# A change to a kernel

A Trainium2 kernel in raw Bass. Each change is traced through the code before it is run; then its result is given, and at the end why.

## The inputs

The reference program's inputs, by name, type and shape:

~~~text
x: float32 [128, 32, 256]
ctx_768: float32 [128, 257, 192]
L0_xattn_Wq: float32 [256, 512]
L0_xattn_Wk: float32 [192, 512]
L0_xattn_Wv: float32 [192, 512]
L0_xattn_Wo: float32 [512, 256]
L0_xattn_bo: float32 [256]
L0_attn_ln_g: float32 [256]
L0_attn_ln_b: float32 [256]
L0_attn_Wx: float32 [256, 256]
L0_attn_Ww: float32 [256, 256]
L0_attn_bw: float32 [256]
L0_attn_Wk: float32 [256, 256]
L0_attn_Wv: float32 [256, 256]
L0_attn_Wr: float32 [256, 256]
L0_attn_Wo: float32 [256, 256]
L0_ffn_U1: float32 [256, 64]
L0_ffn_V1: float32 [64, 1024]
L0_ffn_b1: float32 [1024]
L0_ffn_U2: float32 [1024, 64]
L0_ffn_V2: float32 [64, 256]
L0_ffn_b2: float32 [256]
~~~

## The kernel

This version passes the check below. Parts that the changes do not touch are left out, as marked.

~~~python
from contextlib import ExitStack
import concourse.bass as bass
import concourse.mybir as mybir
import numpy as np
F32 = mybir.dt.float32
F32R = mybir.dt.float32r
U8 = mybir.dt.uint8
ACT = mybir.ActivationFunctionType
ALU = mybir.AluOpType
AX = mybir.AxisListType
B, S, D = 128, 32, 256
L, C = 257, 192
H, DH = 8, 64
INNER = H * DH
F, R = 1024, 64
G = 8
NG = B // G
T = G * S
P = 128
LP = L + 1
LT = 2
SCALE = DH ** -0.5
EPS = 1e-5
A_MIN = 2.0 ** -25
BLK = 8
NB = S // BLK
RING = 3
BANKS = 4
PREP, HERE, POST, FFN, END = 1, 0, -1, -2, -3
FILL1 = [["Sq", "Qf", "WV"], ["O2"], [], ["Qa0"], [], ["Qa1", "H0"], ["Qb"], ["Sp", "H2"]]
FILL2 = [[], ["Y3", "Y1", "XT"], ["q0", "q2", "Y2", "XT2"], ["z", "q1", "XT3"], ["q3", "k", "Pf"], ["r"], ["v"],
         ["TP"]]
NEXT, OLD, OLDER = NG - 1, NG - 2, NG - 3
ENDING = {(NG, 0): [("Sq", OLD), ("WV", NEXT), ("Qf", OLDER)], (NG, 1): [("O2", OLD), ("Y3", OLDER), ("Y1", NEXT)],
          (NG, 2): [("Y2", OLD), ("XT2", NEXT)], (NG, 3): [("z", NEXT)], (NG, 4): [("k", NEXT), ("XT3", OLD)],
          (NG, 5): [("r", NEXT), ("Pf", OLD)], (NG, 6): [("v", NEXT), ("H0", OLD)],
          (NG, 7): [("H2", OLD), ("Qf", OLD), ("Sp", NEXT)],
          (NG + 1, 0): [("Sq", NEXT), ("Y3", OLD), ("O2", NEXT)], (NG + 1, 2): [("Y2", NEXT)],
          (NG + 1, 3): [("XT3", NEXT)], (NG + 1, 4): [("Pf", NEXT)], (NG + 1, 5): [("H0", NEXT)],
          (NG + 1, 7): [("H2", NEXT), ("Qf", NEXT), ("Y3", NEXT)]}
BEGINNING = {1: ["XT"], 2: ["q0", "q2", "q1", "q3"], 3: ["Qa0"], 5: ["Qa1"], 6: ["Qb"]}
BUSY = {("Y2", OLD): 4, ("XT2", NEXT): 5, ("H2", OLD): 2, ("Y3", OLD): 1, ("O2", NEXT): 3, ("Y2", NEXT): 9,
        ("XT3", NEXT): 1, ("Pf", NEXT): 1, ("H2", NEXT): 3, ("Qf", NEXT): 1}
TILES = {"WV": ["WV0", "WV1"]}
# ... lines 45 to 48 left out
SHIFT = {"XT": PREP, "TP": HERE}
# ... lines 50 to 54 left out
FIRST, LAST = -1, NG + 1
# ... lines 56 to 69 left out
def bank_table():
    table = {}
    for i in range(FIRST, LAST + 1):
        for b in range(G):
            for part in fills(i, b):
                for name, g in part:
                    for n in TILES.get(name, [name]):
                        k = len(table)
                        table[n, g] = (k % BANKS, k // BANKS + 1)
    return table
BANK = bank_table()
HATS = 9
DECAYS = 5
class Chain:
    def __init__(self, engine, sem):
        self.engine, self.sem, self.k = engine, sem, 0
    def sign(self, instruction):
        instruction.then_inc(self.sem, 1)
        self.k += 1
        return self.k
    def need(self, k):
        self.engine.wait_ge(self.sem, k)
    def link(self, instruction):
        self.need(self.sign(instruction))
def build(nc, a, out):
    with ExitStack() as ctx:
        def sb(name, shape, dt=F32):
            return ctx.enter_context(nc.sbuf_tensor(name, shape, dt))
        def ps(name, shape):
            return ctx.enter_context(nc.psum_tensor(name, shape, F32))
        def sem(name):
            return ctx.enter_context(nc.semaphore(name))
        wq_h, wq_l = (sb(n, [P, 2, INNER], F32R) for n in ("wq_h", "wq_l"))
        wk = sb("wk", [P, 4, C])
        wv_w = sb("wv", [P, 2, H, DH])
        wo_h, wo_l = (sb(n, [P, 4, D], F32R) for n in ("wo_h", "wo_l"))
        w2_h, w2_l = (sb(n, [P, 3, 2, D], F32R) for n in ("w2_h", "w2_l"))
        wz_h, wz_l = (sb(n, [P, 2, D], F32R) for n in ("wz_h", "wz_l"))
        wo2_h, wo2_l = (sb(n, [P, 2, D], F32R) for n in ("wo2_h", "wo2_l"))
        u1, u2 = sb("u1", [P, 2, 2 * R]), sb("u2", [P, 8, R])
        v1, v2 = sb("v1", [P, F]), sb("v2", [P, D])
        bo, b2 = sb("bo", [P, D]), sb("b2", [P, D])
        vecs = sb("vecs", [P, 14])
        ident = sb("ident", [P, P])
        mask = sb("mask", [P, P], U8)
        head = sb("head", [P, 2, 2, H])
        same = sb("same", [P, G])
        diag = sb("diag", [P, S])
        raw_t = [sb(f"raw_t{i}", [P, 2, LP]) for i in range(RING)]
        raw_n = [sb(f"raw_n{i}", [P, LT, C]) for i in range(RING)]
# ... lines 120 to 125 left out
        psp = sb("psp", [P, G, S])
# ... lines 127 to 136 left out
        xn1, xt2 = sb("xn1", [P, 2, D]), sb("xt2", [P, 2, T])
        xt2_h, xt2_l = (sb(n, [P, 2, T], F32R) for n in ("xt2_h", "xt2_l"))
        at, kt, rt_, vt = (sb(n, [P, 2, T]) for n in ("at", "kt", "rt", "vt"))
        su, inv = sb("su", [P, 2 * T]), sb("inv", [P, 2 * T])
        tot, itot, pr = sb("tot", [P, T // 2]), sb("itot", [P, T // 4]), sb("pr", [P, T // 4, 4])
        wb, cf = sb("wb", [P, T // 16, NB]), sb("cf", [P, T // 16, 9])
        ke, rhat = sb("ke", [P, 2 * T]), sb("rhat", [P, 2 * T])
        khat = sb("khat", [P, NB * (2 * T + BLK)])
        s2 = sb("s2", [P, 8, P])
        o2_h, o2_l = (sb(n, [P, 2, T], F32R) for n in ("o2_h", "o2_l"))
        xn2, xt3 = sb("xn2", [P, 2, D]), sb("xt3", [P, 2, T])
        pf, qf = sb("pf", [P, T]), sb("qf", [P, T])
        hid = sb("hid", [P, 8, T])
        ob = sb("ob", [P, 2, D])
        wxt_raw, ww_raw, tail_t = hid[:, 0:2], hid[:, 2:4], hid[:, 4].rearrange("p (c b) -> p c b", c=2)
        vt_all = hid[:, 5:7].rearrange("p c t -> p (c t)")
        raw_w = qk[1][:].rearrange("p b s -> p (b s)")
        w2_raw, wo_raw, wo2_raw = raw_w[:, 0:1536], raw_w[:, 1536:2560], raw_w[:, 2560:3072]
        wq_raw = khat[:, 0:1024]
        mask_raw, bw_raw = hid[:, 7, 0:P], hid[:, 7, P:P + 2]
        scores = ps("scores", [P, 2, 512])
        ptp = ps("ptp", [P, LT, 256])
        acc = ps("acc", [P, 2, 256])
        gb = [ps(f"gb{i}", [P, 2, 256]) for i in range(BANKS)]
        wq_in, wk_in, id_in, small_in, wb_in, x_in, xb_in, vsp_in, vt_out, out_done = (
            sem(n) for n in ("wq_in", "wk_in", "id_in", "small_in", "wb_in", "x_in", "xb_in", "vsp_in", "vt_out",
                             "out_done"))
        ctxt_in = [sem(f"ctxt_in{i}") for i in range(RING)]
        ctxn_in = [sem(f"ctxn_in{i}") for i in range(RING)]
        bank_filled = [sem(f"bank_filled{i}") for i in range(BANKS)]
        bank_drained = [sem(f"bank_drained{i}") for i in range(BANKS)]
        names = ("half_ready zeros_ready small_ready scores_ready nmax_ready exp_ready probs_ready pt_ready ptev_ready "
                 "acc_ready pc_ready ptm_ready var0_ready var1_ready var2_ready rstd0_ready rstd1_ready rstd2_ready xn0_ready xn1_ready xn2_ready xb_ready ob_ready "
                 "wq_ready weights_ready wz_h_ready xt1_h_ready xt2_h_ready xt2_l_ready o_h_ready o2_h_ready tanh_ready dec_ready hat_ready dve_chain").split()
        s = {n: sem(n) for n in names}
        x_v = a["x"].rearrange("(g t p) d -> g p t d", g=NG, p=P)
        out_v = out.rearrange("(g t p) d -> g p t d", g=NG, p=P)
        ctxt_v, ctxn_v = a["ctx_t"], a["ctx_n"]
        scratch = nc.dram_tensor("tail_values", [B, INNER], F32, kind="Internal").ap()
        SMALL = [(mask_raw, a["mask"]), (bw_raw, a["bw"]), (head[:], a["head"]), (same[:], a["same"]),
                 (diag[:], a["diag"]), (vecs[:, 0:2], a["ln_g"]), (vecs[:, 2:4], a["ln_b"]),
                 (vecs[:, 6:14], a["b1"])]
        WEIGHTS = [(wv_w[:], a["wv"]), (tail_t, a["ctx_tail"]), (bo[:], a["bo"]), (wo_raw, a["wo"].rearrange("p c d -> p (c d)")),
                   (wxt_raw, a["wxt"]), (ww_raw, a["ww"]), (w2_raw[:, 0:512], a["wk2"].rearrange("p c d -> p (c d)")), (w2_raw[:, 512:1024], a["wv2"].rearrange("p c d -> p (c d)")),
                   (w2_raw[:, 1024:1536], a["wr2"].rearrange("p c d -> p (c d)")), (wo2_raw, a["wo2"].rearrange("p c d -> p (c d)")), (u1[:], a["u1"]), (v1[:], a["v1"]),
                   (u2[:], a["u2"]), (v2[:], a["v2"]), (b2[:], a["b2"])]
        W_S, W_B = 16 * len(SMALL), 16 * len(WEIGHTS)
        block = ctx.enter_context(nc.Block())
        @block.sync
        def _(sp):
            def load_t(n):
                if n >= RING:
                    sp.wait_ge(s["scores_ready"], 2 * (n - RING + 1))
                sp.dma_start(raw_t[n % RING][:], ctxt_v[n]).then_inc(ctxt_in[n % RING], 16)
            def load_n(n):
                if n >= RING:
                    sp.wait_ge(s["acc_ready"], 3 * (n - RING + 1))
                sp.dma_start(raw_n[n % RING][:], ctxn_v[n]).then_inc(ctxn_in[n % RING], 16)
            def load_x(g):
                if g > 0:
                    sp.wait_ge(s["xn0_ready"], g)
                sp.dma_start(xin[:], x_v[g]).then_inc(x_in, 16)
            def load_xb(g):
                if g > 0:
                    bank, k = BANK["Y1", g - 1]
                    sp.wait_ge(bank_drained[bank], k)
                sp.dma_start(xb[:], x_v[g]).then_inc(xb_in, 16)
            def load_tail_values(g):
                if g == 0:
                    sp.wait_ge(s["zeros_ready"], 1)
                    sp.wait_ge(vt_out, 16)
                else:
                    bank, k = BANK["WV1", g - 1]
                    sp.wait_ge(bank_filled[bank], k)
                for h in range(H):
                    cols = slice(h * DH, (h + 1) * DH)
                    for half in range(2):
                        sp.dma_start(vsp[half * 64 + h:half * 64 + 64:H, cols], scratch[g * G:(g + 1) * G, cols])\
                            .then_inc(vsp_in, 16)
            def store(g):
                bank, k = BANK["Y3", g]
                sp.wait_ge(bank_drained[bank], k)
                sp.dma_start(out_v[g], ob[:]).then_inc(out_done, 16)
            load_x(0)
            sp.dma_start(ident[:], a["ident"]).then_inc(id_in, 16)
            sp.dma_start(wk[:], a["wk"]).then_inc(wk_in, 16)
            load_t(0)
# ... lines 224 to 230 left out
            for i in range(0, LAST + 2):
                for b in range(G):
# ... lines 233 to 241 left out
                    if n + RING < B:
                        load_t(n + RING)
                        load_n(n + RING)
            sp.wait_ge(out_done, 16 * NG)
        @block.tensor
        def _(pe):
            mm = nc.tensor.matmul
            def tile(name, g):
                bank, k = BANK[name, g]
                if k > 1:
                    pe.wait_ge(bank_drained[bank], k - 1)
                return gb[bank]
            def done(name, g, last):
                last.then_inc(bank_filled[BANK[name, g][0]], 1)
            def drained(name, g):
                bank, k = BANK[name, g]
                pe.wait_ge(bank_drained[bank], k)
            def terms(out_, factors):
                products = [(w, x) for (w_h, w_l), (x_h, x_l) in factors
                            for w, x in ((w_h, x_h), (w_l, x_h), (w_h, x_l))]
                for k, (w, x) in enumerate(products):
                    last = mm(out_, w, x, start=k == 0, stop=k == len(products) - 1)
                return last
            def turn(name, g):
                x_, ready = {"XT": (xn0, "xn0_ready"), "XT2": (xn1, "xn1_ready"), "XT3": (xn2, "xn2_ready")}[name]
                out_ = tile(name, g)
                pe.wait_ge(s[ready], g + 1)
                for t in range(2):
                    for c in range(2):
                        last = nc.tensor.transpose(out_[:, c, t * P:(t + 1) * P], x_[:, t, c * P:(c + 1) * P],
                                                   ident[:])
                done(name, g, last)
            def q(p, g):
                out_ = tile(f"q{p}", g)
                drained("XT", g)
                if g == 0 and p == 0:
                    pe.wait_ge(s["wq_ready"], 1)
                p_ = slice(p * P, (p + 1) * P)
                last = terms(out_[:, 0], [((wq_h[:, c, p_], wq_l[:, c, p_]), (xt1_h[:, c], xt1_l[:, c]))
                                          for c in range(2)])
                done(f"q{p}", g, last)
            def qk_wide(j, g):
                even, odd = tile(f"Qa{j}e", g), tile(f"Qa{j}o", g)
                drained(f"q{j}", g)
                drained(f"q{j + 2}", g)
                if g == 0 and j == 0:
                    pe.wait_ge(wk_in, 16)
                for k in range(2):
                    p = j + 2 * k
                    last_even = mm(even[:, k], wk[0:64, p, 0:P], qs[0:64, p], start=True, stop=True)
                    last_odd = mm(odd[:, k], wk[64:128, p, 0:P], qs[64:128, p], start=True, stop=True)
                done(f"Qa{j}e", g, last_even)
                done(f"Qa{j}o", g, last_odd)
            def qk_rest(g):
                even, odd = tile("Qbe", g), tile("Qbo", g)
                for j in range(2):
                    for k in range(2):
                        p, half = j + 2 * k, slice(64 * k, 64 * k + 64)
                        last_even = mm(even[half, j], wk[0:64, p, P:C], qs[0:64, p], start=True, stop=True)
                        last_odd = mm(odd[half, j], wk[64:128, p, P:C], qs[64:128, p], start=True, stop=True)
                done("Qbe", g, last_even)
                done("Qbo", g, last_odd)
# ... lines 304 to 317 left out
            def turn_probs(n):
                pe.wait_ge(s["probs_ready"], n + 1)
                if n > 0:
                    pe.wait_ge(s["ptev_ready"], n)
                for r in range(2):
                    for t in range(LT):
                        last = nc.tensor.transpose(ptp[:, t, r * P:(r + 1) * P],
                                                   probs[n % 2][:, r, t * P:(t + 1) * P], ident[:])
                last.then_inc(s["pt_ready"], 1)
# ... lines 327 to 340 left out
            def tail_values():
                out_ = tile("VT", 0)
                pe.wait_ge(wb_in, W_B)
                flat = out_[:].rearrange("p c t -> p (c t)")
                mm(flat, tail_t[:, 0], wv_w[:, 0].rearrange("p h d -> p (h d)"), start=True, stop=False)
                last = mm(flat, tail_t[0:64, 1], wv_w[0:64, 1].rearrange("p h d -> p (h d)"), start=False, stop=True)
                done("VT", 0, last)
            def wz_product():
                out_ = tile("WZ", 0)
                pe.wait_ge(wb_in, W_B)
                for i in range(2):
                    for j in range(2):
                        last = mm(out_[:, i], wxt_raw[:, j, i * P:(i + 1) * P], ww_raw[:, j], start=j == 0,
                                  stop=j == 1)
                done("WZ", 0, last)
            def turn_tails(g):
                out_ = tile("TP", g)
                pe.wait_ge(s["ptm_ready"], (g + 1) * G)
                for r in range(2):
                    last = mm(out_[:, 0, 0:S], ptm[g % 2][:, r].rearrange("p a b h -> p (a b h)"), diag[:],
                              start=r == 0, stop=r == 1)
                done("TP", g, last)
            def wv(g):
                out_ = [tile("WV0", g), tile("WV1", g)]
                pe.wait_ge(s["pc_ready"], (g + 1) * G)
                def head(h, w, x_, start=False, stop=False):
                    return mm(out_[h // 4][64 * (h % 2):64 * (h % 2) + 64, h % 4 // 2], w, x_, start=start, stop=stop)
# ... lines 368 to 370 left out
                drained("TP", g)
                pe.wait_ge(vsp_in, 256 * (g + 1))
                for i in range(2):
                    for h in pairs[i]:
# ... lines 375 to 382 left out
            def y1(g):
                out_ = tile("Y1", g)
                drained("WV1", g)
                if g == 0:
                    pe.wait_ge(s["weights_ready"], 1)
                for t in range(2):
                    t_ = slice(t * P, (t + 1) * P)
                    last = terms(out_[:, t], [((o_h[:, p, t_], o_l[:, p, t_]), (wo_h[:, p], wo_l[:, p]))
                                              for p in range(4)])
                done("Y1", g, last)
            def project(name, g):
                w_h, w_l = {"z": (wz_h, wz_l), "k": (w2_h[:, 0], w2_l[:, 0]), "r": (w2_h[:, 2], w2_l[:, 2])}[name]
                out_ = tile(name, g)
                if name == "z":
                    pe.wait_ge(s["xt2_l_ready"], g + 1)
                    if g == 0:
                        drained("WZ", 0)
                for o in range(2):
                    o_ = slice(o * P, (o + 1) * P)
                    last = terms(out_[:, o], [((w_h[:, c, o_], w_l[:, c, o_]), (xt2_h[:, c], xt2_l[:, c]))
                                              for c in range(2)])
                done(name, g, last)
            def v(g):
                out_ = tile("v", g)
                for t in range(2):
                    t_ = slice(t * P, (t + 1) * P)
                    last = terms(out_[:, t], [((xt2_h[:, c, t_], xt2_l[:, c, t_]), (w2_h[:, 1, c], w2_l[:, 1, c]))
                                              for c in range(2)])
                done("v", g, last)
            def s_tiles(c, g):
                even, odd = tile(f"S{2 * c}", g), tile(f"S{2 * c + 1}", g)
                pe.wait_ge(s["hat_ready"], HATS * (g + 1))
                for t in range(2):
                    t_ = slice(t * P, (t + 1) * P)
# ... lines 417 to 426 left out
            def o2_(g):
                out_ = tile("O2", g)
                drained("S3", g)
                drained("v", g)
                for j in range(8):
                    t, h = j // 4, j % 4
                    r0 = 64 * (h % 2)
                    last = mm(out_[r0:r0 + 64, h // 2, t * P:(t + 1) * P], vt[:, t, h * 64:(h + 1) * 64], s2[:, j],
                              start=True, stop=True)
                done("O2", g, last)
            def y2(g):
                out_ = tile("Y2", g)
                drained("O2", g)
                for t in range(2):
                    t_ = slice(t * P, (t + 1) * P)
                    last = terms(out_[:, t], [((o2_h[:, c, t_], o2_l[:, c, t_]), (wo2_h[:, c], wo2_l[:, c]))
                                              for c in range(2)])
                done("Y2", g, last)
            def pf_(g):
                out_ = tile("Pf", g)
                drained("XT3", g)
                for c in range(2):
                    last = mm(out_[:, 0], u1[:, c], xt3[:, c], start=c == 0, stop=c == 1)
                done("Pf", g, last)
            def hidden(i, g):
                even, odd = tile(f"H{i}", g), tile(f"H{i + 1}", g)
                drained("Pf", g)
                for c in range(2):
                    f = (2 * i + 2 * c) * P
                    last_even = mm(even[:, c], v1[0:64, f:f + P], pf[0:64], start=True, stop=True)
                    last_odd = mm(odd[:, c], v1[64:128, f + P:f + 2 * P], pf[64:128], start=True, stop=True)
                done(f"H{i}", g, last_even)
                done(f"H{i + 1}", g, last_odd)
            def qf_(g):
                out_ = tile("Qf", g)
                drained("H3", g)
                for c in range(8):
                    r0 = 64 * (c % 2)
                    last = mm(out_[r0:r0 + 64, 0], u2[:, c], hid[:, c], start=c < 2, stop=c > 5)
                done("Qf", g, last)
            def y3(g):
                out_ = tile("Y3", g)
                drained("Qf", g)
                for t in range(2):
                    last = mm(out_[:, t], qf[:, t * P:(t + 1) * P], v2[:], start=True, stop=True)
                done("Y3", g, last)
            steps = {"WV": wv, "Y1": y1, "v": v, "O2": o2_, "Y2": y2, "Pf": pf_, "Qf": qf_, "Y3": y3,
                     "TP": turn_tails, "VT": lambda g: tail_values(), "WZ": lambda g: wz_product()}
            for n in ("XT", "XT2", "XT3"):
                steps[n] = lambda g, n=n: turn(n, g)
            for n in "zkr":
                steps[n] = lambda g, n=n: project(n, g)
            for i in range(4):
                steps[f"q{i}"] = lambda g, i=i: q(i, g)
            steps["Sp"], steps["Sq"] = lambda g: s_tiles(0, g), lambda g: s_tiles(1, g)
            for j in range(2):
                steps[f"Qa{j}"] = lambda g, j=j: qk_wide(j, g)
            steps["Qb"] = qk_rest
            for i in (0, 2):
                steps[f"H{i}"] = lambda g, i=i: hidden(i, g)
            def stay_busy(count):
                pe.wait_ge(s["exp_ready"], 2 * B)
                for k in range(count):
                    mm(scores[:, 0, 0:256], ident[:], v1[:, 0:256], start=True, stop=True)
            pe.wait_ge(id_in, 16)
            for i in range(FIRST, LAST + 1):
                for b in range(G):
                    n = i * G + b
                    before, behind = fills(i, b)
                    if 0 <= n < B:
                        turn_probs(n)
                    if 0 <= n + 1 < B:
                        score(n + 1)
# ... lines 500 to 508 left out
        def _(act):
            go = nc.scalar.activation
            def wait_tile(name, g):
                bank, k = BANK[name, g]
                act.wait_ge(bank_filled[bank], k)
                return gb[bank]
            def drain(name, g, last):
                last.then_inc(bank_drained[BANK[name, g][0]], 1)
            def exps(n):
                act.wait_ge(s["nmax_ready"], n + 1)
                if n > 1:
                    act.wait_ge(s["ptm_ready"], n - 1)
                for r in range(2):
                    go(probs[n % 2][:, r, 0:L], scores[:, r, 0:L], ACT.Exp, bias=nmax[:, r:r + 1],
                       accum_out=rsum[:, r:r + 1]).then_inc(s["exp_ready"], 1)
            def pt_out(n):
                act.wait_ge(s["pt_ready"], n + 1)
                go(pt[:], ptp[:], ACT.Copy).then_inc(s["ptev_ready"], 1)
            def pc_out(n):
                act.wait_ge(s["acc_ready"], 3 * n + 3)
                b = n % G
                go(pc[:, :, b * S:(b + 1) * S],
                   acc[:].rearrange("p c (h s) -> p (c h) s", h=H)[:, 0:H + H // 2], ACT.Copy)\
                    .then_inc(s["pc_ready"], 1)
            def step(name, g):
                if name in ("Y1", "Y2", "Y3", "TP") or name[0] == "S":
                    return
                for n in TILES.get(name, [name]):
                    t = wait_tile(n, g)
                    if n == "XT":
                        go(xt1_h[:], t[:], ACT.Copy).then_inc(s["xt1_h_ready"], 1)
                    elif n == "XT2":
                        for c in range(2):
                            last = go(xt2[:, c], t[:, c], ACT.Identity, scale=vecs[:, c:c + 1],
                                      bias=vecs[:, 2 + c:3 + c])
                        drain(n, g, last)
                        bank, k = BANK["XT2", g]
                        act.wait_ge(bank_drained[bank], k)
                        go(xt2_h[:], xt2[:], ACT.Copy).then_inc(s["xt2_h_ready"], 1)
                    elif n == "XT3":
                        drain(n, g, go(xt3[:], t[:], ACT.Copy))
                    elif n[0] == "q":
                        drain(n, g, go(qs[:, int(n[1])], t[:, 0], ACT.Copy, scale=SCALE))
                    elif n[:2] in ("Qa", "Qb"):
                        of_batch = "p k (b s) -> p k b s"
                        if n[1] == "a":
                            h = 2 * int(n[2]) + (n[3] == "o")
                            to = qk[g % 2][:, :, 0:256].rearrange("p b (k h s) -> p k h b s", k=2, s=S)[:, :, h]
                        else:
                            to = qk[g % 2][:, :, 256:384].rearrange("p b (j o s) -> p o j b s", o=2, s=S)                                [:, int(n[2] == "o")]
                        drain(n, g, go(to, t[:].rearrange(of_batch, b=G), ACT.Copy))
                    elif n[:2] == "WV":
                        go(o_h[:, 2 * int(n[2]):2 * int(n[2]) + 2], t[:], ACT.Copy).then_inc(s["o_h_ready"], 1)
                    elif n == "VT":
                        drain(n, g, go(vt_all, t[:].rearrange("p c t -> p (c t)"), ACT.Copy))
                    elif n == "WZ":
                        go(wz_h[:], t[:], ACT.Copy).then_inc(s["wz_h_ready"], 1)
                    elif n == "z":
                        for c in range(2):
                            last = go(at[:, c], t[:, c], ACT.Tanh, scale=0.5, bias=vecs[:, 4 + c:5 + c])
                        last.then_inc(s["tanh_ready"], 1)
                        act.wait_ge(s["tanh_ready"], 2 * g + 1)
                        drain(n, g, go(at[:], at[:], ACT.Copy, scale=-0.5, bias=0.5))
                    elif n == "r":
                        go(rt_[:], t[:], ACT.Tanh, scale=0.5).then_inc(s["tanh_ready"], 1)
                        act.wait_ge(s["tanh_ready"], 2 * g + 2)
                        drain(n, g, go(rt_[:], rt_[:], ACT.Copy, scale=0.5, bias=0.5))
                    elif n == "k":
                        drain(n, g, go(kt[:], t[:], ACT.Copy))
                    elif n == "v":
                        drain(n, g, go(vt[:], t[:], ACT.Copy))
                    elif n == "O2":
                        go(o2_h[:], t[:], ACT.Copy).then_inc(s["o2_h_ready"], 1)
                    elif n == "Pf":
                        drain(n, g, go(pf[:], t[:, 0], ACT.Copy))
                    elif n[0] == "H":
                        i = int(n[1])
                        for c in range(2):
                            f = 4 * (i // 2) + 2 * c + i % 2
                            last = go(hid[:, f], t[:, c], ACT.Gelu_apprx_tanh, bias=vecs[:, 6 + f:7 + f])
                        drain(n, g, last)
                    elif n == "Qf":
                        drain(n, g, go(qf[:], t[:, 0], ACT.Copy))
            act.dma_start(wq_raw, a["wq"].rearrange("p c d -> p (c d)")).then_inc(wq_in, 16)
            for dst, src in SMALL:
                act.dma_start(dst, src).then_inc(small_in, 16)
            act.wait_ge(s["half_ready"], 1)
            go(warm[:], half[:], ACT.Exp)
            act.wait_ge(s["xn0_ready"], 1)
            act.dma_start(xin[:], x_v[1]).then_inc(x_in, 16)
            for i in range(FIRST, LAST + 1):
                for b in range(G):
# ... lines 601 to 604 left out
                    if i == 0 and b == 3:
                        act.wait_ge(s["weights_ready"], 1)
                    if 0 <= n < B:
                        pt_out(n)
# ... lines 609 to 612 left out
                    if i == 0 and b == 3:
                        bank, k = BANK["VT", 0]
                        act.wait_ge(bank_drained[bank], k)
                        act.dma_start(scratch, vt_all).then_inc(vt_out, 16)
                    if 0 <= n < B:
# ... lines 618 to 621 left out
        def _(dve):
# ... lines 623 to 626 left out
            def wait_tile(name, g):
                bank, k = BANK[name, g]
                dve.wait_ge(bank_filled[bank], k)
                return gb[bank]
            def drain(name, g, last):
                last.then_inc(bank_drained[BANK[name, g][0]], 1)
            def drained(name, g):
                bank, k = BANK[name, g]
                dve.wait_ge(bank_drained[bank], k)
            def norm_stats(x, ln):
                for t in range(2):
                    last = v_.bn_stats(stats[:, ln, t], x[:, t])
                link(last)
                for t in range(2):
                    last = v_.bn_aggr(mv[:, ln, t], stats[:, ln, t])
                link(last)
                v_.tensor_scalar(ve[:, ln], mv[:, ln, :, 1], EPS * EPS / (1.0 + EPS) if ln == 1 else EPS, None,
                                 ALU.add).then_inc(s[f"var{ln}_ready"], 1)
            def norm_apply(x, ln, g, xn_):
                dve.wait_ge(s[f"rstd{ln}_ready"], g + 1)
                for t in range(2):
                    last = v_.tensor_scalar(xn_[:, t], x[:, t], mv[:, ln, t, 0:1], rstd[:, ln, t:t + 1],
                                            ALU.subtract, ALU.mult)
                last.then_inc(s[f"xn{ln}_ready"], 1)
            def nmaxs(n):
                dve.wait_ge(s["scores_ready"], 2 * n + 2)
                v_.tensor_reduce(nmax[:], scores[:, :, 0:L], AX.X, ALU.max, negate=True)\
                    .then_inc(s["nmax_ready"], 1)
            def norm_probs(n):
                dve.wait_ge(s["exp_ready"], 2 * n + 2)
                link(v_.reciprocal(rinv[:], rsum[:]))
                p_ = probs[n % 2]
                v_.tensor_tensor(p_[:, :, 0:L], p_[:, :, 0:L],
                                 rinv[:].rearrange("p (r o) -> p r o", o=1).to_broadcast([P, 2, L]),
                                 ALU.mult).then_inc(s["probs_ready"], 1)
# ... lines 662 to 666 left out
            def decay(g, k, instruction):
                instruction.then_inc(s["dec_ready"], 1)
            def decayed(g, k):
                dve.wait_ge(s["dec_ready"], DECAYS * g + k)
            def step(n, g):
                if n == "ln0":
                    dve.wait_ge(x_in, 16 * (g + 1))
                    norm_stats(xin, 0)
                elif n == "xn0":
                    if g > 0:
                        bank, k = BANK["XT", g - 1]
                        dve.wait_ge(bank_filled[bank], k)
                    norm_apply(xin, 0, g, xn0)
                elif n == "xn1":
                    norm_apply(x12[g % 2], 1, g, xn1)
                elif n == "xn2":
                    norm_apply(x12[g % 2], 2, g, xn2)
                elif n == "XT":
                    t = wait_tile(n, g)
                    dve.wait_ge(s["xt1_h_ready"], g + 1)
                    drain(n, g, v_.tensor_tensor(xt1_l[:], t[:], xt1_h[:].bitcast(F32), ALU.subtract))
                elif n == "XT2":
                    dve.wait_ge(s["xt2_h_ready"], g + 1)
                    v_.tensor_tensor(xt2_l[:], xt2[:], xt2_h[:].bitcast(F32), ALU.subtract)\
                        .then_inc(s["xt2_l_ready"], 1)
                elif n[:2] == "WV":
                    j = int(n[2])
                    t = wait_tile(n, g)
                    dve.wait_ge(s["o_h_ready"], 2 * g + j + 1)
                    j_ = slice(2 * j, 2 * j + 2)
                    drain(n, g, v_.tensor_tensor(o_l[:, j_], t[:], o_h[:, j_].bitcast(F32), ALU.subtract))
                elif n == "O2":
                    t = wait_tile(n, g)
                    dve.wait_ge(s["o2_h_ready"], g + 1)
                    drain(n, g, v_.tensor_tensor(o2_l[:], t[:], o2_h[:].bitcast(F32), ALU.subtract))
                elif n == "WZ":
                    t = wait_tile(n, g)
                    dve.wait_ge(s["wz_h_ready"], 1)
                    drain(n, g, v_.tensor_tensor(wz_l[:], t[:], wz_h[:].bitcast(F32), ALU.subtract))
                elif n == "psp":
# ... lines 707 to 710 left out
                elif n == "Y1":
                    dve.wait_ge(s["xb_ready"], g + 1)
                    t = wait_tile(n, g)
                    drain(n, g, v_.tensor_tensor(x12[g % 2][:], t[:], xb[:], ALU.add))
# ... lines 715 to 721 left out
                elif n == "Y3":
                    dve.wait_ge(s["ob_ready"], g + 1)
                    t = wait_tile(n, g)
                    drain(n, g, v_.tensor_tensor(ob[:], t[:], ob[:], ALU.add))
# ... lines 726 to 748 left out
                    need(marks["i2"])
                    decay(g, 4, v_.tensor_tensor(pr[:], inv[:].rearrange("p (m h j) -> p m h j", h=2, j=4)[:, :, 1],
                                                 halves[:, :, 1:2].to_broadcast([P, T // 4, 4]), ALU.mult))
                elif n == "cf":
                    v_.tensor_copy(cf[:, :, 0:9:4], firsts[:, :, 1:NB])
                    link(v_.tensor_tensor(wb[:].rearrange("p n (q o) -> p (n q) o", o=1), halves[:, :, 0:1],
                                          halves[:, :, 1:2], ALU.mult))
                    link(v_.tensor_tensor(cf[:, :, 3:8:4], wb[:, :, 1:3], firsts[:, :, 2:4], ALU.mult))
                    decay(g, 5, v_.tensor_tensor(cf[:, :, 6:7], wb[:, :, 1:2], cf[:, :, 7:8], ALU.mult))
            GAPS = [[["psp-1"], [], ["S2-2", "S3-2", "WV0-1", "WV1-1"]],
                    [[], [], ["O2-2", "Y3-3", "Y1-1"]],
                    [["XT+1", "xn1-1"], [], []],
                    [["Y2-2"], ["XT2-1", "xn2-2"], []],
                    [[], ["su-1"], ["i0-1", "i1-1", "i2-1", "ti-1"]],
                    [["ln0+2"], ["pr-1", "cf-1"], []],
                    [["xn0+2"], [], []],
                    [[], [], ["S0-1", "S1-1"]]]
            def gap(i, b, k):
                for item in GAPS[b][k]:
                    n, g = item[:-2], i + int(item[-2:])
                    if 0 <= g < NG:
                        step(n, g)
            v_.memset(half[:], -0.5).then_inc(s["half_ready"], 1)
            step("ln0", 0)
            step("xn0", 0)
            def split(raw, hi, lo, then=None):
                link(v_.tensor_copy(hi, raw))
                last = v_.tensor_tensor(lo, raw, hi.bitcast(F32), ALU.subtract)
                if then is not None:
                    last.then_inc(then, 1)
            def constants():
                dve.wait_ge(s["wq_ready"], 1)
                v_.memset(vsp[:], 0.0).then_inc(s["zeros_ready"], 1)
                v_.memset(s2[:], 0.0)
                v_.memset(su[:], 1.0)
                v_.memset(inv[:], 1.0)
                v_.memset(khat[:], 0.0)
                dve.wait_ge(small_in, W_S)
                v_.tensor_copy(mask[:], mask_raw)
                v_.tensor_scalar(vecs[:, 4:6], bw_raw, 0.5, None, ALU.mult)
                v_.tensor_scalar(vecs[:, 0:2], vecs[:, 0:2], (1.0 + EPS) ** -0.5, None, ALU.mult)\
                    .then_inc(s["small_ready"], 1)
                dve.wait_ge(s["small_ready"], 1)
            whole, of_three = "p c d -> p (c d)", "p w c d -> p (w c d)"
            w2_parts = [x[:].rearrange(of_three) for x in (w2_h, w2_l)]
            dve.wait_ge(wq_in, 16)
            split(wq_raw, wq_h[:].rearrange(whole), wq_l[:].rearrange(whole), s["wq_ready"])
            for i in range(FIRST, LAST + 2):
                for b in range(G):
# ... lines 798 to 806 left out
                        constants()
                    if (i, b) == (0, 0):
                        dve.wait_ge(wb_in, W_B)
                        split(w2_raw[:, 0:1024], *(x[:, 0:1024] for x in w2_parts))
                    if (i, b) == (0, 1):
                        split(wo_raw, wo_h[:].rearrange(whole), wo_l[:].rearrange(whole))
                    if (i, b) == (0, 2):
                        split(w2_raw[:, 1024:1536], *(x[:, 1024:1536] for x in w2_parts))
                        split(wo2_raw, wo2_h[:].rearrange(whole), wo2_l[:].rearrange(whole), s["weights_ready"])
                    if (i, b) == (0, 5):
                        step("WZ", 0)
        @block.gpsimd
        def _(pool):
            p_ = nc.gpsimd
            def drained(name, g):
                bank, k = BANK[name, g]
                pool.wait_ge(bank_drained[bank], k)
            def tail_column(n):
                g, b = n // G, n % G
                pool.wait_ge(s["probs_ready"], n + 1)
                if b == 0 and g > 1:
                    bank, k = BANK["TP", g - 2]
                    pool.wait_ge(bank_filled[bank], k)
                p_.tensor_tensor(ptm[g % 2][:, :, :, b],
                                 probs[n % 2][:, :, L - 1:L].rearrange("p r (o u) -> p r o u", o=1)
                                 .to_broadcast([P, 2, 2, H]), head[:], ALU.mult).then_inc(s["ptm_ready"], 1)
            def hat(n, g):
# ... lines 834 to 840 left out
                if n == "k0":
                    drained("k", g)
                    pool.wait_ge(s["dec_ready"], decays + 1)
                    i = p_.tensor_tensor(own[:, :, :, 0:4], k_[:, :, :, 0], su_[:, :, :, 0], ALU.mult)
                elif n == "k1":
# ... lines 846 to 848 left out
                elif n == "k2":
                    pool.wait_ge(s["dec_ready"], decays + 3)
                    pool.wait_ge(s["hat_ready"], done + 2)
                    i = p_.tensor_tensor(own[:, :, :, 4:8], ke[:].rearrange(of_block, q=NB, h=2, j=4)[:, :, :, 1],
                                         itot[:].rearrange("p (n q o) -> p q n o", q=NB, o=1)
                                         .to_broadcast([P, NB, T // 16, 4]), ALU.mult)
                elif n == "k3":
                    pool.wait_ge(s["hat_ready"], done + 1)
                    i = p_.tensor_tensor(ke[:].rearrange(of_block, q=NB, h=2, j=4)[:, :, :, 0], own[:, :, :, 0:4],
                                         tot[:].rearrange("p (n q h) -> p q n h", q=NB, h=2)[:, :, :, 1:2]
                                         .to_broadcast([P, NB, T // 16, 4]), ALU.mult)
                elif n[0] == "x":
                    q = int(n[1])
                    pool.wait_ge(s["dec_ready"], decays + 5)
                    pool.wait_ge(s["hat_ready"], done + 4)
                    n_blocks = "p (n i) -> p n i"
                    i = p_.tensor_tensor(
# ... lines 866 to 870 left out
                else:
                    h = int(n[1])
                    drained("r", g)
                    pool.wait_ge(s["dec_ready"], decays + 4)
                    factor = pr[:] if h else inv[:].rearrange(by_half, h=2, j=4)[:, :, 0]
                    i = p_.tensor_tensor(rhat[:].rearrange(by_half, h=2, j=4)[:, :, h],
                                         rt_[:].rearrange("p c t -> p (c t)").rearrange(by_half, h=2, j=4)[:, :, h],
                                         factor, ALU.mult)
                i.then_inc(s["hat_ready"], 1)
            def rows(x):
                return x[:].rearrange("p (o d) -> p o d", o=1).to_broadcast([P, 2, D])
            def residual(g):
                if g == 0:
                    pool.wait_ge(wb_in, W_B)
                pool.wait_ge(xb_in, 16 * (g + 1))
                p_.tensor_tensor(xb[:], xb[:], rows(bo), ALU.add).then_inc(s["xb_ready"], 1)
            def residual2(g):
                drained("Y2", g)
                if g > 0:
                    pool.wait_ge(out_done, 16 * g)
                p_.tensor_tensor(ob[:], x12[g % 2][:], rows(b2), ALU.add).then_inc(s["ob_ready"], 1)
            def rstds(ln, g):
                pool.wait_ge(s[f"var{ln}_ready"], g + 1)
                p_.tensor_tensor(rstd[:, ln], ve[:, ln], half[:], ALU.pow).then_inc(s[f"rstd{ln}_ready"], 1)
            STEPS = [[[], []], [[], ["ln1-1"]], [[], []], [["ln2-2"], []], [[], ["xb+0"]],
                     [["ln0+2", "k0-1", "k1-1"], ["k2-1", "k3-1", "x1-1", "x2-1", "x3-1"]], [[], ["r0-1", "r1-1"]],
                     [[], ["ob-2"]]]
            def part(i, b, k):
                for item in STEPS[b][k]:
                    name, g = item[:-2], i + int(item[-2:])
                    if 0 <= g < NG:
                        if name[:2] == "ln":
                            rstds(int(name[2]), g)
                        elif name == "xb":
                            residual(g)
                        elif name == "ob":
                            residual2(g)
                        else:
                            hat(name, g)
# ... lines 910 to 919 left out
def causal_mask():
    t = np.arange(P)
    key, query = t[:, None], t[None, :]
    return ((key // S == query // S) & (key <= query)).astype(np.float32)
def chunks(w, p=P):
    return np.ascontiguousarray(w.reshape(-1, p, w.shape[-1]).transpose(1, 0, 2))
def kernel(x, ctx_768, L0_xattn_Wq, L0_xattn_Wk, L0_xattn_Wv, L0_xattn_Wo, L0_xattn_bo, L0_attn_ln_g,
# ... lines 927 to 943 left out
    u1 = chunks(np.asarray(L0_ffn_U1))
    v1, v2 = np.asarray(L0_ffn_V1), np.asarray(L0_ffn_V2)
# ... lines 946 to 950 left out
    def column(v):
        return np.ascontiguousarray(np.asarray(v).reshape(-1, P).T)
    def rows(v):
        return np.ascontiguousarray(np.broadcast_to(np.asarray(v), (P, D)))
# ... lines 955 to 968 left out
    a = {n: nc.dram_tensor(f"in_{n}", v.shape, mybir.dt.from_np(v.dtype), kind="ExternalInput").ap()
         for n, v in arrays.items()}
    out = nc.dram_tensor("out", (B * S, D), F32, kind="ExternalOutput").ap()
# ... lines 972 to 975 left out
~~~

## The check

Each version is built for the chip and then run in the instruction-level simulator with its race detector on. The run must end, and the outputs must be finite and agree with the reference within bounds. A version can fail by a data race, a semaphore race, a deadlock, NaN or inf, wrong values, a read of memory that it has not written, or a refusal by the build. The simulator fills memory that was never written with NaN and refuses most reads of bytes that still belong to an earlier tile.

## Change 1, to the kernel above

~~~diff
--- before.py
+++ after.py
@@ -31,7 +31,7 @@
 FILL2 = [[], ["Y3", "Y1", "XT"], ["q0", "q2", "Y2", "XT2"], ["z", "q1", "XT3"], ["q3", "k", "Pf"], ["r"], ["v"],
          ["TP"]]
 NEXT, OLD, OLDER = NG - 1, NG - 2, NG - 3
-ENDING = {(NG, 0): [("Sq", OLD), ("WV", NEXT), ("Qf", OLDER)], (NG, 1): [("O2", OLD), ("Y3", OLDER), ("Y1", NEXT)],
+ENDING = {(NG, 0): [("Sq", OLD), ("Qf", OLDER), ("WV", NEXT)], (NG, 1): [("O2", OLD), ("Y3", OLDER), ("Y1", NEXT)],
           (NG, 2): [("Y2", OLD), ("XT2", NEXT)], (NG, 3): [("z", NEXT)], (NG, 4): [("k", NEXT), ("XT3", OLD)],
           (NG, 5): [("r", NEXT), ("Pf", OLD)], (NG, 6): [("v", NEXT), ("H0", OLD)],
           (NG, 7): [("H2", OLD), ("Qf", OLD), ("Sp", NEXT)],
@@ -106,8 +106,10 @@
         w2_h, w2_l = (sb(n, [P, 3, 2, D], F32R) for n in ("w2_h", "w2_l"))
         wz_h, wz_l = (sb(n, [P, 2, D], F32R) for n in ("wz_h", "wz_l"))
         wo2_h, wo2_l = (sb(n, [P, 2, D], F32R) for n in ("wo2_h", "wo2_l"))
-        u1, u2 = sb("u1", [P, 2, 2 * R]), sb("u2", [P, 8, R])
-        v1, v2 = sb("v1", [P, F]), sb("v2", [P, D])
+        u2 = sb("u2", [P, 8, R])
+        u1_h, u1_l = (sb(n, [P, 2, 2 * R], F32R) for n in ("u1_h", "u1_l"))
+        v1_h, v1_l = (sb(n, [P, F], F32R) for n in ("v1_h", "v1_l"))
+        v2_h, v2_l = (sb(n, [P, D], F32R) for n in ("v2_h", "v2_l"))
         bo, b2 = sb("bo", [P, D]), sb("b2", [P, D])
         vecs = sb("vecs", [P, 14])
         ident = sb("ident", [P, P])
@@ -144,8 +146,9 @@
         khat = sb("khat", [P, NB * (2 * T + BLK)])
         s2 = sb("s2", [P, 8, P])
         o2_h, o2_l = (sb(n, [P, 2, T], F32R) for n in ("o2_h", "o2_l"))
-        xn2, xt3 = sb("xn2", [P, 2, D]), sb("xt3", [P, 2, T])
-        pf, qf = sb("pf", [P, T]), sb("qf", [P, T])
+        xn2 = xn1
+        xt3_h, xt3_l = (sb(n, [P, 2, T], F32R) for n in ("xt3_h", "xt3_l"))
+        pf_h, pf_l, qf_h, qf_l = (sb(n, [P, T], F32R) for n in ("pf_h", "pf_l", "qf_h", "qf_l"))
         hid = sb("hid", [P, 8, T])
         ob = sb("ob", [P, 2, D])
         wxt_raw, ww_raw, tail_t = hid[:, 0:2], hid[:, 2:4], hid[:, 4].rearrange("p (c b) -> p c b", c=2)
@@ -153,6 +156,8 @@
         raw_w = qk[1][:].rearrange("p b s -> p (b s)")
         w2_raw, wo_raw, wo2_raw = raw_w[:, 0:1536], raw_w[:, 1536:2560], raw_w[:, 2560:3072]
         wq_raw = khat[:, 0:1024]
+        v1_raw = s2[:].rearrange("p t q -> p (t q)")
+        u1_raw, v2_raw = ke[:, 0:256], ke[:, 256:512]
         mask_raw, bw_raw = hid[:, 7, 0:P], hid[:, 7, P:P + 2]
         scores = ps("scores", [P, 2, 512])
         ptp = ps("ptp", [P, LT, 256])
@@ -167,7 +172,7 @@
         bank_drained = [sem(f"bank_drained{i}") for i in range(BANKS)]
         names = ("half_ready zeros_ready small_ready scores_ready nmax_ready exp_ready probs_ready pt_ready ptev_ready "
                  "acc_ready pc_ready ptm_ready var0_ready var1_ready var2_ready rstd0_ready rstd1_ready rstd2_ready xn0_ready xn1_ready xn2_ready xb_ready ob_ready "
-                 "wq_ready weights_ready wz_h_ready xt1_h_ready xt2_h_ready xt2_l_ready o_h_ready o2_h_ready tanh_ready dec_ready hat_ready dve_chain").split()
+                 "wq_ready v1_ready xt3_h_ready pf_h_ready qf_h_ready weights_ready wz_h_ready xt1_h_ready xt2_h_ready xt2_l_ready o_h_ready o2_h_ready tanh_ready dec_ready hat_ready dve_chain").split()
         s = {n: sem(n) for n in names}
         x_v = a["x"].rearrange("(g t p) d -> g p t d", g=NG, p=P)
         out_v = out.rearrange("(g t p) d -> g p t d", g=NG, p=P)
@@ -178,8 +183,8 @@
                  (vecs[:, 6:14], a["b1"])]
         WEIGHTS = [(wv_w[:], a["wv"]), (tail_t, a["ctx_tail"]), (bo[:], a["bo"]), (wo_raw, a["wo"].rearrange("p c d -> p (c d)")),
                    (wxt_raw, a["wxt"]), (ww_raw, a["ww"]), (w2_raw[:, 0:512], a["wk2"].rearrange("p c d -> p (c d)")), (w2_raw[:, 512:1024], a["wv2"].rearrange("p c d -> p (c d)")),
-                   (w2_raw[:, 1024:1536], a["wr2"].rearrange("p c d -> p (c d)")), (wo2_raw, a["wo2"].rearrange("p c d -> p (c d)")), (u1[:], a["u1"]), (v1[:], a["v1"]),
-                   (u2[:], a["u2"]), (v2[:], a["v2"]), (b2[:], a["b2"])]
+                   (w2_raw[:, 1024:1536], a["wr2"].rearrange("p c d -> p (c d)")), (wo2_raw, a["wo2"].rearrange("p c d -> p (c d)")), (u1_raw, a["u1"].rearrange("p c r -> p (c r)")), (v1_raw, a["v1"]),
+                   (u2[:], a["u2"]), (v2_raw, a["v2"]), (b2[:], a["b2"])]
         W_S, W_B = 16 * len(SMALL), 16 * len(WEIGHTS)
         block = ctx.enter_context(nc.Block())
         @block.sync
@@ -445,16 +450,18 @@
             def pf_(g):
                 out_ = tile("Pf", g)
                 drained("XT3", g)
-                for c in range(2):
-                    last = mm(out_[:, 0], u1[:, c], xt3[:, c], start=c == 0, stop=c == 1)
+                if g == 0:
+                    pe.wait_ge(s["v1_ready"], 1)
+                last = terms(out_[:, 0], [((u1_h[:, c], u1_l[:, c]), (xt3_h[:, c], xt3_l[:, c])) for c in range(2)])
                 done("Pf", g, last)
             def hidden(i, g):
                 even, odd = tile(f"H{i}", g), tile(f"H{i + 1}", g)
                 drained("Pf", g)
                 for c in range(2):
                     f = (2 * i + 2 * c) * P
-                    last_even = mm(even[:, c], v1[0:64, f:f + P], pf[0:64], start=True, stop=True)
-                    last_odd = mm(odd[:, c], v1[64:128, f + P:f + 2 * P], pf[64:128], start=True, stop=True)
+                    for k, (w, x) in enumerate(((v1_h, pf_h), (v1_l, pf_h), (v1_h, pf_l))):
+                        last_even = mm(even[:, c], w[0:64, f:f + P], x[0:64], start=k == 0, stop=k == 2)
+                        last_odd = mm(odd[:, c], w[64:128, f + P:f + 2 * P], x[64:128], start=k == 0, stop=k == 2)
                 done(f"H{i}", g, last_even)
                 done(f"H{i + 1}", g, last_odd)
             def qf_(g):
@@ -468,7 +475,8 @@
                 out_ = tile("Y3", g)
                 drained("Qf", g)
                 for t in range(2):
-                    last = mm(out_[:, t], qf[:, t * P:(t + 1) * P], v2[:], start=True, stop=True)
+                    t_ = slice(t * P, (t + 1) * P)
+                    last = terms(out_[:, t], [((qf_h[:, t_], qf_l[:, t_]), (v2_h[:], v2_l[:]))])
                 done("Y3", g, last)
             steps = {"WV": wv, "Y1": y1, "v": v, "O2": o2_, "Y2": y2, "Pf": pf_, "Qf": qf_, "Y3": y3,
                      "TP": turn_tails, "VT": lambda g: tail_values(), "WZ": lambda g: wz_product()}
@@ -487,7 +495,7 @@
             def stay_busy(count):
                 pe.wait_ge(s["exp_ready"], 2 * B)
                 for k in range(count):
-                    mm(scores[:, 0, 0:256], ident[:], v1[:, 0:256], start=True, stop=True)
+                    mm(scores[:, 0, 0:256], ident[:], wv_w[:, 0, 0:4].rearrange("p h d -> p (h d)"), start=True, stop=True)
             pe.wait_ge(id_in, 16)
             for i in range(FIRST, LAST + 1):
                 for b in range(G):
@@ -546,7 +554,7 @@
                         act.wait_ge(bank_drained[bank], k)
                         go(xt2_h[:], xt2[:], ACT.Copy).then_inc(s["xt2_h_ready"], 1)
                     elif n == "XT3":
-                        drain(n, g, go(xt3[:], t[:], ACT.Copy))
+                        go(xt3_h[:], t[:], ACT.Copy).then_inc(s["xt3_h_ready"], 1)
                     elif n[0] == "q":
                         drain(n, g, go(qs[:, int(n[1])], t[:, 0], ACT.Copy, scale=SCALE))
                     elif n[:2] in ("Qa", "Qb"):
@@ -580,7 +588,7 @@
                     elif n == "O2":
                         go(o2_h[:], t[:], ACT.Copy).then_inc(s["o2_h_ready"], 1)
                     elif n == "Pf":
-                        drain(n, g, go(pf[:], t[:, 0], ACT.Copy))
+                        go(pf_h[:], t[:, 0], ACT.Copy).then_inc(s["pf_h_ready"], 1)
                     elif n[0] == "H":
                         i = int(n[1])
                         for c in range(2):
@@ -588,7 +596,7 @@
                             last = go(hid[:, f], t[:, c], ACT.Gelu_apprx_tanh, bias=vecs[:, 6 + f:7 + f])
                         drain(n, g, last)
                     elif n == "Qf":
-                        drain(n, g, go(qf[:], t[:, 0], ACT.Copy))
+                        go(qf_h[:], t[:, 0], ACT.Copy).then_inc(s["qf_h_ready"], 1)
             act.dma_start(wq_raw, a["wq"].rearrange("p c d -> p (c d)")).then_inc(wq_in, 16)
             for dst, src in SMALL:
                 act.dma_start(dst, src).then_inc(small_in, 16)
@@ -678,9 +686,21 @@
                         dve.wait_ge(bank_filled[bank], k)
                     norm_apply(xin, 0, g, xn0)
                 elif n == "xn1":
+                    if g > 1:
+                        bank, k = BANK["XT3", g - 2]
+                        dve.wait_ge(bank_filled[bank], k)
                     norm_apply(x12[g % 2], 1, g, xn1)
                 elif n == "xn2":
+                    bank, k = BANK["XT2", min(g + 1, NG - 1)]
+                    dve.wait_ge(bank_filled[bank], k)
                     norm_apply(x12[g % 2], 2, g, xn2)
+                elif n in ("XT3", "Pf", "Qf"):
+                    t = wait_tile(n, g)
+                    t = t[:] if n == "XT3" else t[:, 0]
+                    hi, lo, ready = {"XT3": (xt3_h, xt3_l, "xt3_h_ready"), "Pf": (pf_h, pf_l, "pf_h_ready"),
+                                     "Qf": (qf_h, qf_l, "qf_h_ready")}[n]
+                    dve.wait_ge(s[ready], g + 1)
+                    drain(n, g, v_.tensor_tensor(lo[:], t, hi[:].bitcast(F32), ALU.subtract))
                 elif n == "XT":
                     t = wait_tile(n, g)
                     dve.wait_ge(s["xt1_h_ready"], g + 1)
@@ -755,16 +775,17 @@
                                           halves[:, :, 1:2], ALU.mult))
                     link(v_.tensor_tensor(cf[:, :, 3:8:4], wb[:, :, 1:3], firsts[:, :, 2:4], ALU.mult))
                     decay(g, 5, v_.tensor_tensor(cf[:, :, 6:7], wb[:, :, 1:2], cf[:, :, 7:8], ALU.mult))
-            GAPS = [[["psp-1"], [], ["S2-2", "S3-2", "WV0-1", "WV1-1"]],
+            GAPS = [[["psp-1"], [], ["S2-2", "S3-2", "Qf-3", "WV0-1", "WV1-1"]],
                     [[], [], ["O2-2", "Y3-3", "Y1-1"]],
                     [["XT+1", "xn1-1"], [], []],
                     [["Y2-2"], ["XT2-1", "xn2-2"], []],
-                    [[], ["su-1"], ["i0-1", "i1-1", "i2-1", "ti-1"]],
+                    [["XT3-2"], ["su-1"], ["i0-1", "i1-1", "i2-1", "ti-1", "Pf-2"]],
                     [["ln0+2"], ["pr-1", "cf-1"], []],
                     [["xn0+2"], [], []],
                     [[], [], ["S0-1", "S1-1"]]]
+            AT_END = ["Qf-3", "S2-2", "S3-2"]
             def gap(i, b, k):
-                for item in GAPS[b][k]:
+                for item in AT_END if (i, b, k) == (NG + 1, 0, 2) else GAPS[b][k]:
                     n, g = item[:-2], i + int(item[-2:])
                     if 0 <= g < NG:
                         step(n, g)
@@ -779,7 +800,6 @@
             def constants():
                 dve.wait_ge(s["wq_ready"], 1)
                 v_.memset(vsp[:], 0.0).then_inc(s["zeros_ready"], 1)
-                v_.memset(s2[:], 0.0)
                 v_.memset(su[:], 1.0)
                 v_.memset(inv[:], 1.0)
                 v_.memset(khat[:], 0.0)
@@ -813,6 +833,12 @@
                     if (i, b) == (0, 2):
                         split(w2_raw[:, 1024:1536], *(x[:, 1024:1536] for x in w2_parts))
                         split(wo2_raw, wo2_h[:].rearrange(whole), wo2_l[:].rearrange(whole), s["weights_ready"])
+                    if (i, b) == (0, 3):
+                        split(u1_raw, *(x[:].rearrange("p c r -> p (c r)") for x in (u1_h, u1_l)))
+                        split(v2_raw, v2_h[:], v2_l[:])
+                        split(v1_raw, v1_h[:], v1_l[:], s["v1_ready"])
+                        dve.wait_ge(s["v1_ready"], 1)
+                        v_.memset(s2[:], 0.0)
                     if (i, b) == (0, 5):
                         step("WZ", 0)
         @block.gpsimd
~~~

### Trace

1. Hunks, in order.
 - `ENDING[(NG, 0)]`: Qf(13) now precedes WV(15), which changes `BANK`.
 - Buffers: `u1`, `v1`, `v2`, `xt3`, `pf` and `qf` become F32R pairs. `xn2 = xn1`.
 - Staging: `v1_raw` is in `s2`; `u1_raw` and `v2_raw` are in `ke`.
 - Four new semaphores, and new DMA targets in `WEIGHTS`.
 - PE: `pf_`, `hidden` and `y3` use three products; `stay_busy` reads `wv_w`.
 - ACT: XT3, Pf and Qf write the high part and no longer drain.
 - DVE: new waits before xn1 and xn2, a step for the low parts, `GAPS`, `AT_END`, and the s2 memset moved to (0, 3).

2. Staging shapes. `ke` is [P, 512]: u1 takes 2·128 = 256 columns and v2 takes the other 256. `s2` is [P, 8, 128] = 1024 columns = F. `WEIGHTS` still has 15 entries, so `W_B` = 240. DVE waits for `W_B` at (0, 0), before the (0, 3) splits, so the raw bytes are written before they are read.

3. Do the staging buffers meet another writer? The memset of `s2` has left `constants`, so it cannot race the DMA. The new memset follows `dve.wait_ge(s["v1_ready"], 1)`, signed by the last read of `v1_raw`. The first use of `s2` is after S0 of group 0 at (1, 7). `ke` is first written by Pool for group 0 at i = 1, b = 5, behind `dec_ready` increments that DVE makes after (0, 3). The Trainium skill calls the VectorE queue strict FIFO. In `split`, `link` separates the write of hi from its read. PE waits `v1_ready` before Pf(0), whose increment comes from the last of the three splits, so u1 and v2 are covered as well. No fault here.

4. High and low parts, RAW. ACT writes `xt3_h` and increments `xt3_h_ready`. DVE waits `g + 1`, subtracts, and its completion increments `bank_drained`. PE's `drained("XT3", g)` therefore covers both parts. Pf and Qf have the same form. ACT and DVE never touch the bank together, because DVE waits for ACT's increment.

5. WAR on those pairs: could ACT write `xt3_h` for g while Pf(g-1) reads it? ACT waits for XT3(g) filled; PE issues that after Pf(g-1), and the skill has TensorE matmuls complete in program order. For `pf_h`, H2(g-1) is at b = 7 of the trip before Pf(g). For `qf_h`, Y3(g-1) is at b = 1 before Qf(g) at b = 0. In the ending Y3(14) is in (17, 0), before Qf(15) in (17, 7), and Y3(13) in (16, 1) comes before Qf(14) in (16, 7). Ordered.

6. Accumulation. In `hidden`, even and odd tiles lie in two banks, and each c runs k = 0, 1, 2 to its end before the next c starts. A later `start=True` clears only bits of a finished group in the 2 KiB bank. In `y3`, t = 0 closes before t = 1. Operands: 64 partitions from 0 or 64, N = 256, output 128 partitions; both operands are F32R. The row positions 0 and 64 are legal; the skill states no bar to F32R there, so a small risk from the build remains.

7. The alias. xn2(g) runs at i = g+2, b = 3 and overwrites xn1(g+1). It waits for XT2(g+1) filled; at i = 2 that is XT2(1), and DVE's own `XT2-1` just before already waited for its `xt2_h_ready`. At i = 17, g = 15, `min` gives XT2(15), long filled. xn1(g) at i = g+1, b = 2 overwrites xn2(g-2), written at i = g, and waits for XT3(g-2) filled. For g = 1 at i = 2 no xn2 has yet been written, and XT2(0) was covered at i = 1 by DVE's XT2 step. For g = 15 it waits for XT3(13) of trip 15. No race or cycle.

8. Deadlock at b = 0. PE order is S2, S3, Qf, WV0, WV1; WV1 takes the bank of S2. DVE drains S2, S3, Qf(i-3), WV0, WV1, the same order. At i = 16 the reordered `ENDING` gives S(14), Qf(13), WV(15), matching DVE.

9. The ending, where Qf(14) is filled in (16, 7). The tile run is H2, H3, Qf, S0, S1, S2, S3 on banks m, m+1, m+2, m+3, m, m+1, m+2. S0 and S1 need no Qf drain, so DVE passes `S0-1`, `S1-1` at (16, 7). S3(15) does need it: with the ordinary list DVE would wait on S3 before draining Qf. `AT_END = ["Qf-3", "S2-2", "S3-2"]` puts Qf(17-3 = 14) first, so S3 gets its bank. Y3(14) and O2(15) then follow; DVE's O2-before-Y3 order is harmless, since O2 takes the bank after Y3's.

10. Last trip. XT3(15) is filled in (17, 3) and drained at (17, 4, 0); Pf(15) at (17, 4, 2). Qf(15) is drained through `Qf-3` at i = 18, which `range(FIRST, LAST + 2)` reaches, and Y3(15) at (18, 1). PE's last Y3 waits for that Qf drain, and DVE asks nothing of PE before it.

11. Middle trip, b = 3 to 5. DVE waits XT3 at (i, 4, 0), as it waits XT from b = 1 at (2, 0). Pf is filled in b = 4 and drained by DVE in gap 2 of that same b; H0 follows at b = 5. PE's q3, k and Pf need ACT drains and the XT3 drain. At (16, 4), k takes Y1's bank and XT3 takes Y2's, drained at (16, 1) and (16, 3); PE is not held. ACT must reach Pf without anything DVE does after gap 2. ACT's loop lines and `fills` are partly left out, so this rests on their visible pattern, and is the least provable wait.

12. `stay_busy` reads `wv_w[:, 0, 0:4]`, 4·64 = 256 columns, already loaded and consumed by PE. `same` and other constants are untouched.

13. Space. Removed are 12 KiB (v1 4, v2 1, u1 1, xn2 2, xt3 2, pf and qf 2) and added are 20 KiB (8, 2, 2, 4, 4), a growth of 8192 bytes. The printed buffers total 135368 of about 212992 bytes, which leaves 77624 for those left out; their shapes are not printed, so the total cannot be formed. Uses visible for `qk` (24 KiB), `pc`, `o_h`, `o_l`, `x12`, `probs`, `xin` and the rest point to roughly 72 KiB. That is near the limit, but under it.

14. Weighing: no printed line shows a fault. The riskiest new access is xn2 overwriting the shared `xn1`, closed by `dve.wait_ge(bank_filled[bank], k)` on XT2(g+1). The riskiest new wait, S3(15) behind Qf(14), is closed by `AT_END`. Residual risks are space and the same-b Pf wait. The forecast is a pass.

Verdict before the run: it passes the check (chance of passing: 82 in 100).

### Result

The version passed the check. It also gave the right result on a Trainium2 chip.

## Why change 1 passed

A near version deadlocked:

~~~text
DeadlockException: Deadlock detected!
simulate(): machine quiescent with 20 timeline(s) still parked — deadlock:
  core 0 I-10658: parked on SemWait { wait: SyncWait { sync_type: semaphore, id: 116, ant_name: Some("bank_filled0"), wait_mode: sem_ge_imm, wait_value: Some(135), wait_reg: None }, receive_overhead_ns: 8 }
  core 0 I-13016: parked on SemWait { wait: SyncWait { sync_type: semaphore, id: 117, ant_name: Some("bank_filled1"), wait_mode: sem_ge_imm, wait_value: Some(134), wait_reg: None }, receive_overhead_ns: 7 }
[cut]
~~~

From that version to this one:

~~~diff
--- before.py
+++ after.py
@@ -784,6 +784,7 @@
                     [["xn0+2"], [], []],
                     [[], [], ["S0-1", "S1-1"]]]
+            AT_END = ["Qf-3", "S2-2", "S3-2"]
             def gap(i, b, k):
-                for item in GAPS[b][k]:
+                for item in AT_END if (i, b, k) == (NG + 1, 0, 2) else GAPS[b][k]:
                     n, g = item[:-2], i + int(item[-2:])
                     if 0 <= g < NG:
~~~

The rule comes from the code: a tile's bank must be drained of its last use before PE refills it. In the ending, PE issues H2, H3, Qf(14), S0, S1, then S2(15), S3(15). With 34 tiles a group plus VT and WZ, `BANK` holds 546 tiles. Qf(14) is bank 2 use 133, S2(15) bank 1 use 134, and S3(15) bank 2 use 134. `s_tiles` takes both tiles in `even, odd = tile(...), tile(...)` before any matmul, so even S2 waits for Qf(14)'s drain.

ACT used to drain Qf itself; now DVE does, after its subtraction. At (17, 0, 2) the ordinary list has `"S2-2", "S3-2", "Qf-3"`: DVE waits for S2 first, and the drain stands behind it on the same engine. `AT_END` puts `"Qf-3"` first and cuts the cycle.

The near version's message fits: `bank_filled1` at 134 is the wait for S2(15), by this count DVE's. `bank_filled0` at 135 is O2(15), likely ACT's. The message names semaphores and values, not engines. In `b == 0` of the trips up to 16, PE fills Qf(i-3) after S2 and S3 and before WV0, the same order as DVE's list.

The trace in hindsight. The forecast was right. Step 9 decided it: it found that S3(15) needs Qf(14)'s bank and that `AT_END` drains it first. One detail there is false: "DVE would wait on S3 before draining Qf". `s_tiles` claims both banks first, so DVE would already stop at S2(15), as 134 on `bank_filled1` shows. Steps 2 to 8, 10 and 12 hold when recounted, as do step 13's printed sum of 135368 and growth of 8192 bytes.

Step 11 rested on ACT's left-out loop lines, and step 13's figure of roughly 72 KiB was a guess at left-out shapes. The pass settles both doubts, and step 6's about the build. The separate chip result was right too.

To carry over. When a bank's drain moves to another engine, compare that engine's order of waits with the filling engine's order of tiles in the ending too, and count every bank a step claims before its first matmul.
